# A change to a kernel

A Trainium2 kernel in raw Bass. Each change is traced through the code before it is run; then its result is given, and at the end why.

## The inputs

From the reference program:

~~~python
kernel_name = 'mk_seq_preln_d2_jaxref_r8_4c7b14'
~~~

The reference program's inputs, by name, type and shape:

~~~text
L0_attn_z: float32 [4, 1024, 128]
L0_attn_W_qkv: float32 [384, 128]
L0_ffn_w_gate: float32 [352, 128]
L0_ffn_w_up: float32 [352, 128]
L0_ffn_w_down: float32 [128, 352]
L1_attn_w_qkv: float32 [384, 128]
L1_attn_w_out: float32 [128, 128]
L1_attn_b_out: float32 [128]
L1_ffn_router_w: float32 [128, 8]
L1_ffn_w1: float32 [8, 128, 512]
L1_ffn_w2: float32 [8, 512, 128]
L1_ffn_bias: float32 [1, 1, 128]
~~~

## The kernel

This version passes the check below. Parts that the changes do not touch are left out, as marked.

~~~python
from contextlib import ExitStack
import numpy as np
import concourse.bass as bass
from concourse import mybir
F32 = mybir.dt.float32
BF16 = mybir.dt.bfloat16
I32 = mybir.dt.int32
U32 = mybir.dt.uint32
ALU = mybir.AluOpType
ACT = mybir.ActivationFunctionType
AX = mybir.AxisListType
B, N, D = 4, 1024, 128
H, DH = 16, 8
P = 128
TOK = B * N
T = TOK // P
TB = N // P
CH = 512
NCH = TOK // CH
TC = CH // P
HG = 4
G = B * H // HG
VW = 32
PARTS = 3
KR = PARTS * PARTS * DH
SCALE = float(DH) ** -0.5
I = 352
FC = [(0, 128), (128, 128), (256, 96)]
QB = 16
E = 8
# ... lines 31 to 36 stand in the diff
NUDGE = 1.0 - 2.0 ** -24
MASKED = -1.0e30
class Chain:
    def __init__(self, engine, sem):
        self.engine, self.sem, self.n = engine, sem, 0
    def inc(self, instruction):
        self.n += 1
        instruction.then_inc(self.sem, 1)
        return self.n
    def link(self, instruction):
        self.engine.wait_ge(self.sem, self.inc(instruction))
def bc(ap, n):
    return ap.unsqueeze(2).broadcast_to([ap.shape[0], ap.shape[1], n])
class Program:
    def __init__(self, nc, ctx):
        self.nc, self.ctx = nc, ctx
        self.X = ctx.enter_context(nc.sbuf_tensor("X", [P, T, D], F32))
        self.ident = ctx.enter_context(nc.sbuf_tensor("ident", [P, P], F32))
        self.identb = ctx.enter_context(nc.sbuf_tensor("identb", [P, P], BF16))
        self.maskb = ctx.enter_context(nc.sbuf_tensor("maskb", [P, P], BF16))
        self.qs = nc.dram_tensor("q_parts", [PARTS, B * D, N], BF16, kind="Internal").ap()
# ... lines 58 to 63 stand in the diff
    with ExitStack() as c:
        raw0 = c.enter_context(nc.sbuf_tensor("raw0", [P, 3, D], F32))
        raw1 = c.enter_context(nc.sbuf_tensor("raw1", [P, 3, D], F32))
        raww = c.enter_context(nc.sbuf_tensor("raww", [P, D], F32))
        ps = [c.enter_context(nc.psum_tensor(f"ps_w{i}", [P, CH], F32)) for i in range(3)]
        s_x = c.enter_context(nc.semaphore("x_loaded"))
        s_w = c.enter_context(nc.semaphore("weights_loaded"))
        s_c = c.enter_context(nc.semaphore("constants_made"))
        s_t = c.enter_context(nc.semaphore("weights_turned"))
        s_e = c.enter_context(nc.semaphore("weights_kept"))
        block = c.enter_context(nc.Block())
        @block.sync
        def _(sp):
            for t, w in ((raw0, wqkv0), (raw1, wqkv1)):
                sp.dma_start(t[:, :, :], w.rearrange("(t p) d -> p t d", p=P)).then_inc(s_w, 16)
            sp.dma_start(raww[:, :], wout).then_inc(s_w, 16)
            xv = x.rearrange("b (t p) d -> p (b t) d", p=P)
            for b in range(B):
                sp.dma_start(p.X[:, b * TB:(b + 1) * TB, :], xv[:, b * TB:(b + 1) * TB, :]).then_inc(s_x, 16)
            sp.wait_ge(s_x, 16 * B)
        @block.gpsimd
        def _(pool):
            ch = Chain(pool, s_c)
            ch.inc(pool.memset(p.ident[:, :], 0.0))
            ch.inc(pool.memset(p.identb[:, :], 0.0))
            ch.link(pool.memset(p.maskb[:, :], MASKED))
            for m in (p.ident, p.identb):
                ch.inc(pool.affine_select(out=m[:, :], in_=m[:, :], compare_op=ALU.not_equal, fill=1.0,
                                          base=0, pattern=[[-1, P]], channel_multiplier=1))
            ch.inc(pool.affine_select(out=p.maskb[:, :], in_=p.maskb[:, :], compare_op=ALU.is_gt, fill=0.0,
                                      base=0, pattern=[[-1, P]], channel_multiplier=1))
        @block.tensor
        def _(pe):
            pe.wait_ge(s_c, 6)
            pe.wait_ge(s_w, 48)
            for k, raw in enumerate((raw0, raw1)):
                for t in range(3):
                    last = pe.transpose(ps[k][:, t * P:(t + 1) * P], raw[:, t, :], p.ident[:, :])
                last.then_inc(s_t, 1)
            pe.transpose(ps[2][:, 0:P], raww[:, :], p.ident[:, :]).then_inc(s_t, 1)
        @block.scalar
        def _(act):
            act.wait_ge(s_t, 1)
            act.activation(p.w0[:, :, :].rearrange("p c (h d) -> p c h d", d=DH),
                           ps[0][:, 0:3 * D].rearrange("p (h c d) -> p c h d", c=3, d=DH), ACT.Copy).then_inc(s_e, 1)
            act.wait_ge(s_t, 2)
            act.activation(p.w1[:, 0:3, :], ps[1][:, 0:3 * D].rearrange("p (c e) -> p c e", c=3), ACT.Copy).then_inc(s_e, 1)
            act.wait_ge(s_e, 2)
            for k in range(2):
                src = p.w1[:, k, :].rearrange("p (a two) -> p a two", two=2)
                dst = p.w1[:, 3 + k, :].rearrange("p (a two) -> p a two", two=2)
                act.activation(dst[:, :, 0:1], src[:, :, 1:2], ACT.Copy).then_inc(s_e, 1)
                act.activation(dst[:, :, 1:2], src[:, :, 0:1], ACT.Copy).then_inc(s_e, 1)
            act.wait_ge(s_t, 3)
            act.activation(p.wo[:, :], ps[2][:, 0:P], ACT.Copy).then_inc(s_e, 1)
def norm_steps(p, dve, ch, stats, mv, rstd, out, s_std):
# ... lines 120 to 126 left out
    at = ch.n
    dve.wait_ge(s_std, 1)
    ch.link(dve.reciprocal(rstd[:, :], rstd[:, :]))
    first = ch.n + 1
# ... lines 131 to 136 left out
def norm_sqrt(act, sem, at, rstd, s_std):
    act.wait_ge(sem, at)
    act.activation(rstd[:, :], rstd[:, :], ACT.Sqrt).then_inc(s_std, 1)
def project_phase(p, w, rotary):
# ... lines 141 to 143 left out
    with ExitStack() as c:
        def sb(name, shape, dt=F32):
            return c.enter_context(nc.sbuf_tensor(tag + name, shape, dt))
        def sem(name):
            return c.enter_context(nc.semaphore(name))
        stats, mv, rstd = sb("stats", [P, T, 6]), sb("mv", [P, T, 2]), sb("rstd", [P, T])
        xn, xt = sb("xn", [P, T, D]), sb("xt", [P, TOK])
# ... lines 151 to 156 left out
        psT = [c.enter_context(nc.psum_tensor(tag + f"psT{i}", [P, CH], F32)) for i in range(2)]
        psQ = [c.enter_context(nc.psum_tensor(tag + f"psQ{i}", [P, CH], F32)) for i in range(4)]
        psV = [c.enter_context(nc.psum_tensor(tag + f"psV{i}", [P, CH], F32)) for i in range(2)]
        s_std, s_d = sem("std_taken"), sem("dve_steps")
# ... lines 161 to 165 left out
        s_st = [sem(f"parts_stored{i}") for i in range(2)]
        s_sv = [sem(f"v_stored{i}") for i in range(2)]
        block = c.enter_context(nc.Block())
# ... lines 169 to 171 left out
        def _(pe):
            for t in range(T):
                pe.wait_ge(s_d, NORM_OUT + t)
                if t % TC == 0 and t >= 2 * TC:
                    pe.wait_ge(s_xt, t // TC - 1)
# ... lines 177 to 198 left out
        def _(act):
            norm_sqrt(act, s_d, NORM_AT, rstd, s_std)
            for ci in range(NCH):
                act.wait_ge(s_tr, ci + 1)
                act.activation(xt[:, ci * CH:(ci + 1) * CH], psT[ci % 2][:, :], ACT.Copy).then_inc(s_xt, 1)
            for u, (ci, k) in enumerate(units):
                b = u % 2
                if u >= 2:
                    act.wait_ge(s_st[b], 16 * PARTS * (u // 2))
# ... lines 208 to 226 left out
        def _(pool):
            for i in range(2):
                pool.memset(vb[:, i, :, :, :], 0.0).then_inc(s_pad, 1)
            pool.wait_ge(s_pad, 2)
            for i in range(2):
                pool.memset(vb[:, i, :, :, DH:DH + 1], 1.0).then_inc(s_pad, 1)
        @block.vector
        def _(dve):
# ... lines 235 to 238 left out
            for u, (ci, k) in enumerate(units):
                b = u % 2
                src = psQ[2 * b][:, :]
                if k >= 2:
                    dve.wait_ge(s_q, u + 1)
                    at = ci * CH % N
                    ch.inc(dve.tensor_tensor(rot[:, b, :], psQ[2 * b][:, :], tab[:, 0, at:at + CH], ALU.mult))
                    ch.link(dve.tensor_tensor(rot2[:, b, :], psQ[2 * b + 1][:, :], tab[:, 1, at:at + CH], ALU.mult))
                    dve.tensor_tensor(rot[:, b, :], rot[:, b, :], rot2[:, b, :], ALU.add).then_inc(s_rot, 1)
# ... lines 248 to 254 left out
        def _(sp):
# ... lines 256 to 258 left out
            for ci in range(NCH):
                b, at = ci * CH // N, ci * CH % N
                for k in range(kinds):
                    u = ci * kinds + k
                    sp.wait_ge(s_fin, u + 1)
                    for j in range(PARTS):
                        sp.dma_start(dst[k][j, b * D:(b + 1) * D, at:at + CH],
                                     part[:, u % 2, j, :]).then_inc(s_st[u % 2], 16)
# ... lines 267 to 271 left out
            for i in range(2):
                sp.wait_ge(s_st[i], 16 * PARTS * len(units) // 2)
                sp.wait_ge(s_sv[i], 16 * HG * NCH // 2)
def load_stack(eng, dst, src, g, queries, sem, then=None):
    rows = src.rearrange("a (g h d) n -> a g h d n", h=HG, d=DH)
    n = 0
    for i in range(PARTS):
        for j in range(PARTS):
            at = (i * PARTS + j) * DH
            eng.dma_start(dst[at:at + DH, :, :],
                          rows[i if queries else j, g, :, :, :].rearrange("h d n -> d h n")).then_inc(sem, 16)
# ... lines 283 to 285 left out
def softmax_phase(p, O):
# ... lines 287 to 291 left out
    MMS = HG * TB * 2
    LEAD = 2 * HG
    with ExitStack() as c:
        def sb(name, shape, dt=F32):
            return c.enter_context(nc.sbuf_tensor(name, shape, dt))
        def sem(name):
            return c.enter_context(nc.semaphore(name))
        q = [sb(f"q{i}", [P, HG, N], BF16) for i in range(SETS)]
# ... lines 300 to 305 stand in the diff
        shp = sb("shift_parts", [HG * TB, PARTS, P], BF16)
        psS = [c.enter_context(nc.psum_tensor(f"psS{i}", [P, 2, CH], F32)) for i in range(2)]
        psM = [c.enter_context(nc.psum_tensor(f"psM{i}", [P, CH], F32)) for i in range(3)]
        psO = c.enter_context(nc.psum_tensor("psO", [P, CH], F32))
        s_ld = [sem(f"stacks_loaded{i}") for i in range(SETS)]
        s_sh = sem("shift_loaded")
        s_one = sem("ones_rows")
        s_s, s_e = sem("scores_made"), sem("exps_done")
        s_av, s_ev = sem("quads_summed"), sem("sums_kept")
# ... lines 315 to 320 stand in the diff
        assert TURN == 1
        @block.tensor
        def _(pe):
            pe.wait_ge(s_one, 2 * SETS)
            pe.sem_inc(s_av, 2)
            def max_mm(st, m, base):
                pe.wait_ge(s_r, base + (m if m > 2 else min(m + 1, 2)))
                pe.matmul(psM[m % 3][:, :], q[st][:, m // (2 * TB), m // 2 % TB * P:(m // 2 % TB + 1) * P],
                          k[st][:, m // (2 * TB), m % 2 * CH:(m % 2 + 1) * CH],
                          start=True, stop=True).then_inc(s_m, 1)
            assert MMS == 2 * UNITS
            def max_turn(count):
                pe.wait_ge(s_mc, count)
                pe.transpose(psM[TURN][0:HG * TB, 0:P], nm[:, :], p.ident[:, :]).then_inc(s_m, 1)
# ... lines 335 to 342 left out
            def exp_group(gi, st, following, ahead, loaded=None):
                for u in range(UNITS):
# ... lines 345 to 354 left out
                    if quad < QUADS - 1:
                        turn = [(following, LEAD + 2 * u + n, (gi + 1) * READS) for n in range(2) if following is not None]
                    else:
                        if h == 0 and ahead is not None:
                            pe.wait_ge(s_ld[ahead], loaded)
                        turn = [(ahead, m, (gi + 2) * READS) for m in ((0, 1), (2,), (3,), (4,))[h] if ahead is not None]
                    for x in turn[:1]:
                        max_mm(*x)
                    if u >= HG and h in (1, 2):
                        before = quad - 1
                        if h == 1:
                            pe.wait_ge(s_e, gi * UNITS + (quad * HG + 2))
                            if before % (TB // 2) == 0:
                                pe.wait_ge(s_ev, gi * 2 + (before // (TB // 2) + 1))
# ... lines 369 to 394 left out
        def _(act):
            act.sem_inc(s_e, 2)
            act.sem_inc(s_ev, 1)
            def keep(gi, cq):
                act.wait_ge(s_av, gi * QUADS + ((cq + 1) * (TB // 2) + 2))
# ... lines 400 to 417 left out
        def _(dve):
            dve.sem_inc(s_r, 2)
            def group(g, first=False):
                if not first:
                    dve.wait_ge(s_mc, g)
                for m in range(MMS):
                    dve.wait_ge(s_m, g * READS + (m + 1))
                    dve.tensor_reduce(mh[:, m // 2, m % 2:m % 2 + 1], psM[m % 3][:, :], AX.X, ALU.max).then_inc(s_r, 1)
                dve.wait_ge(s_r, g * READS + (MMS + 2))
                dve.tensor_reduce(nm[:, :], mh[:, :, :], AX.X, ALU.max, negate=True).then_inc(s_mc, 1)
# ... lines 428 to 436 left out
                dve.wait_ge(s_shp, g * 3 + 2)
                dve.tensor_tensor(shp[:, 2, :], ra[:, :], shp[:, 1, :], ALU.subtract).then_inc(s_shp, 1)
            group(0, True)
            with dve.Fori(0, G - 1) as i:
                group(i + 1)
        @block.gpsimd
        def _(pool):
# ... lines 444 to 449 stand in the diff
                load_stack(sp, q[st], p.qs, g, True, s_ld[st])
                load_stack(sp, k[st], p.ks, g, False, s_ld[st])
                sp.dma_start(v[st][:, :, :], p.vs[g, :, :].rearrange("(t q) w -> q t w", q=P)).then_inc(s_ld[st], 16)
            def shift(st, g):
                sp.wait_ge(s_shp, g * 3 + 3)
                for j in range(PARTS):
                    sp.dma_start(q[st][KR + j:KR + j + 1, :, :].rearrange("o h (t n) -> o (h t) n", t=TB),
# ... lines 457 to 474 left out
def causal_phase(p, O, den):
# ... lines 476 to 489 left out
    at = {s: n for n, s in enumerate(seq)}
# ... lines 491 to 493 left out
    with ExitStack() as c:
        def sb(name, shape, dt=F32):
            return c.enter_context(nc.sbuf_tensor(name, shape, dt))
        def sem(name):
            return c.enter_context(nc.semaphore(name))
# ... lines 499 to 509 left out
        block = c.enter_context(nc.Block())
# ... lines 511 to 513 left out
        def _(pool):
            for i in range(2):
                for st in stacks:
                    pool.memset(st[i][:, :, :], 0.0).then_inc(s_z, 1)
        @block.tensor
        def _(pe):
            pe.sem_inc(s_av, 2)
# ... lines 521 to 530 left out
            def group(st, gi, loaded):
                q, k, qr, kr = (s[st] for s in stacks)
                pe.wait_ge(s_ld[st], loaded)
                for u, (kind, x, y) in enumerate(seq):
# ... lines 535 to 552 left out
                    if u in summed:
                        n, half = summed[u]
                        if half == 0:
                            pe.wait_ge(s_e, gi * U + (at["num", n, HG - 1] + 3))
# ... lines 557 to 563 left out
        def _(act):
            act.sem_inc(s_e, 2)
            def group(gi):
                for u, (kind, x, y) in enumerate(seq):
                    if kind == "num" and y == 0:
                        act.wait_ge(s_av, gi * QUADS + (x + 1))
                    if kind == "den":
                        act.wait_ge(s_ds, gi * NDEN + (x * TB + y + 1))
                    act.wait_ge(s_s, gi * U + (u + 1))
                    if kind == "den":
                        act.activation(ex[y % 2][:, :, :], psS[u % 3][:, :, :], ACT.Exp, scale=SCALE).then_inc(s_e, 1)
                    else:
                        a = first_column(pairs[x][0], 2 * pairs[x][1])
                        act.activation(pr[x % 2][:, y, :, a:CH], psS[u % 3][:, :, a:CH], ACT.Exp,
                                       scale=SCALE).then_inc(s_e, 1)
            with act.Fori(0, G) as i:
                group(i)
        @block.vector
        def _(dve):
# ... lines 583 to 604 left out
        def _(sp):
            def load(st, g):
                for s, src, queries in zip(stacks, (p.qs, p.ks, p.qr, p.kr), (True, False, True, False)):
                    load_stack(sp, s[st], src, g, queries, s_ld[st])
                sp.dma_start(v[st][:, :, :], p.vs[g, :, :].rearrange("(t q) w -> q t w", q=P)).then_inc(s_ld[st], 16)
            for s in range(2):
                sp.wait_ge(s_z, 4 * s + 4)
                load(s, s)
            with sp.Fori(0, G // 2 - 1) as i:
                for s in range(2):
                    sp.wait_ge(s_av, i * (2 * QUADS) + ((s + 1) * QUADS + 2))
                    load(s, i * 2 + (s + 2))
def turned_sums(pe, p, O, t, bank):
    for hg in range(HG):
        ins = pe.transpose(bank[:, hg * P:(hg + 1) * P], O[:, t // TB * HG + hg, t % TB * P:(t % TB + 1) * P],
                           p.ident[:, :])
    return ins
def merge0_phase(p, O):
    nc = p.nc
    RING = 4
    with ExitStack() as c:
# ... lines 626 to 628 left out
        s_t = c.enter_context(nc.semaphore("sums_turned"))
        s_d = c.enter_context(nc.semaphore("dve_steps"))
        s_y = c.enter_context(nc.semaphore("sums_divided"))
        block = c.enter_context(nc.Block())
        @block.tensor
        def _(pe):
            for t in range(T):
                if t >= RING:
                    pe.wait_ge(s_y, t - RING + 1)
                turned_sums(pe, p, O, t, ps[t % RING]).then_inc(s_t, 1)
        @block.vector
        def _(dve):
            ch = Chain(dve, s_d)
            for t0 in range(0, T, 2):
                for t in (t0, t0 + 1):
                    dve.wait_ge(s_t, t + 1)
                    v = ps[t % RING][:, :].rearrange("p (h w) -> p h w", w=VW)
                    n = ch.inc(dve.reciprocal(rd[:, t % RING, :], v[:, :, DH]))
                dve.wait_ge(s_d, n)
                for t in (t0, t0 + 1):
                    v = ps[t % RING][:, :].rearrange("p (h w) -> p h w", w=VW)
                    dve.tensor_tensor(y[:, t % RING, :, :], v[:, :, 0:DH], bc(rd[:, t % RING, :], DH),
                                      ALU.mult).then_inc(s_y, 1)
                dve.wait_ge(s_y, t0 + 2)
                for t in (t0, t0 + 1):
                    ch.inc(dve.tensor_tensor(p.X[:, t, :], p.X[:, t, :],
                                             y[:, t % RING, :, :].rearrange("p h d -> p (h d)"), ALU.add))
def quantise(dve, ch, v, amax, rs, magic):
    ch.link(dve.tensor_reduce(amax, v, AX.X, ALU.max, apply_absolute_value=True))
# ... lines 658 to 666 left out
def ffn_phase(p, w_gate, w_up, w_down):
# ... lines 668 to 670 left out
    with ExitStack() as c:
        def sb(name, shape, dt=F32):
            return c.enter_context(nc.sbuf_tensor(name, shape, dt))
        def sem(name):
            return c.enter_context(nc.semaphore(name))
        stats, mv, rstd = sb("f_stats", [P, T, 6]), sb("f_mv", [P, T, 2]), sb("f_rstd", [P, T])
        xn, xt = sb("f_xn", [P, T, D]), sb("f_xt", [P, TOK])
# ... lines 678 to 685 left out
        ht = sb("f_ht", [P, 2, 3, P])
        psT = [c.enter_context(nc.psum_tensor(f"f_psT{i}", [P, CH], F32)) for i in range(2)]
# ... lines 688 to 690 left out
        s_w, s_z = sem("ffn_weights_loaded"), sem("tails_cleared")
        s_d, s_std = sem("dve_steps"), sem("std_taken")
        s_wt, s_wk = sem("weights_turned"), sem("weights_kept")
        s_tr, s_xt = sem("xq_turned"), sem("xt_kept")
        s_g, s_act, s_h = sem("gate_up_made"), sem("gates_done"), sem("hidden_made")
        s_ht, s_hk, s_dn, s_x = sem("hidden_turned"), sem("hidden_kept"), sem("down_made"), sem("x_added")
        block = c.enter_context(nc.Block())
# ... lines 698 to 706 left out
        def _(sp):
            sp.wait_ge(s_z, 2)
            for k, w in enumerate((w_gate, w_up)):
                sp.dma_start(raw[:, 3 * k:3 * k + 2, :], w[0:2 * P, :].rearrange("(t q) d -> q t d", q=P)).then_inc(s_w, 16)
                sp.dma_start(raw[0:FC[2][1], 3 * k + 2, :], w[2 * P:I, :]).then_inc(s_w, 16)
            sp.dma_start(rawd[:, :], w_down).then_inc(s_w, 16)
        @block.gpsimd
        def _(pool):
            for k in range(2):
                pool.memset(raw[:, 3 * k + 2, :], 0.0).then_inc(s_z, 1)
        @block.vector
        def _(dve):
# ... lines 719 to 757 left out
        def _(act):
# ... lines 759 to 786 left out
        def _(pe):
# ... lines 788 to 796 left out
            for t in range(T):
                if t % XC == 0:
                    pe.wait_ge(s_d, xq_count(t // XC))
                if t % TC == 0 and t >= 2 * TC:
                    pe.wait_ge(s_xt, t // TC - 1)
# ... lines 802 to 805 left out
            pe.wait_ge(s_xt, NCH)
            def down(n):
                pe.wait_ge(s_d, hq_count(n))
                for i in range(HC + 1):
# ... lines 810 to 816 left out
                    if i >= 1:
                        t = n * HC + i - 1
                        pe.wait_ge(s_hk, 2 * (t + 1))
                        if t >= 2:
                            pe.wait_ge(s_x, t - 1)
# ... lines 822 to 825 left out
            for n in range(T // HC + 1):
                if n < T // HC:
                    for t in range(n * HC, (n + 1) * HC):
                        if t >= 2:
                            pe.wait_ge(s_h, t - 1)
                        pe.matmul(psG[t % 2][:, 0:I], xt[:, t * P:(t + 1) * P], wg[:, 0, :], start=True, stop=True)
                        pe.matmul(psU[t % 2][:, 0:I], xt[:, t * P:(t + 1) * P], wg[:, 1, :], start=True,
                                  stop=True).then_inc(s_g, 1)
                if n >= 1:
                    down(n - 1)
def merge1_phase(p, O, den, b_out):
    nc = p.nc
    RING = 2
    with ExitStack() as c:
# ... lines 840 to 842 left out
        bias = c.enter_context(nc.sbuf_tensor("m1_bias", [P, D], F32))
        psO = [c.enter_context(nc.psum_tensor(f"m1_psO{i}", [P, CH], F32)) for i in range(RING)]
        psY = [c.enter_context(nc.psum_tensor(f"m1_psY{i}", [P, CH], F32)) for i in range(RING)]
        psX = [c.enter_context(nc.psum_tensor(f"m1_psX{i}", [P, CH], F32)) for i in range(RING)]
        s_b = c.enter_context(nc.semaphore("bias_loaded"))
        s_t = c.enter_context(nc.semaphore("sums_turned"))
        s_d = c.enter_context(nc.semaphore("dve_start"))
        s_y = c.enter_context(nc.semaphore("sums_divided"))
        s_yt = c.enter_context(nc.semaphore("quotients_turned"))
        s_yk = c.enter_context(nc.semaphore("quotients_kept"))
        s_o = c.enter_context(nc.semaphore("out_made"))
        s_x = c.enter_context(nc.semaphore("x_added"))
        block = c.enter_context(nc.Block())
        @block.sync
        def _(sp):
            sp.dma_start(bias[:, :], b_out.unsqueeze(0).broadcast_to([P, D])).then_inc(s_b, 16)
        @block.vector
        def _(dve):
            dve.reciprocal(rd[:, :], den[:, :]).then_inc(s_d, 1)
            dve.wait_ge(s_b, 16)
            dve.tensor_tensor(p.X[:, :, :], p.X[:, :, :], bias[:, :].unsqueeze(1).broadcast_to([P, T, D]),
                              ALU.add).then_inc(s_d, 1)
            dve.wait_ge(s_d, 2)
            rv = rd[:, :].rearrange("p (b a t h) -> p b t a h", b=B, a=HG, t=TB)
            def add_out(ci):
                dve.wait_ge(s_o, ci + 1)
                xs = p.X[:, ci * TC:(ci + 1) * TC, :].rearrange("p t d -> p (t d)")
                dve.tensor_tensor(xs, xs, psX[ci % RING][:, :], ALU.add).then_inc(s_x, 1)
            for t in range(T):
                dve.wait_ge(s_t, t + 1)
                r = rv[:, t // TB, t % TB, :, :].unsqueeze(3).broadcast_to([P, HG, HG, DH])
                dve.tensor_tensor(y[:, t, :].rearrange("p (a h d) -> p a h d", a=HG, d=DH),
                                  psO[t % RING][:, :].rearrange("p (a h w) -> p a h w", a=HG, w=VW)[:, :, :, 0:DH], r,
                                  ALU.mult).then_inc(s_y, 1)
# ... lines 877 to 881 left out
        def _(act):
            for ci in range(NCH):
                act.wait_ge(s_yt, ci + 1)
                if ci >= RING:
                    act.wait_ge(s_o, ci - RING + 1)
                act.activation(yt[:, ci % RING, :], psY[ci % RING][:, :], ACT.Copy).then_inc(s_yk, 1)
        @block.tensor
        def _(pe):
            def finish(ci):
                pe.wait_ge(s_y, (ci + 1) * TC)
                if ci >= RING:
                    pe.wait_ge(s_yk, ci - RING + 1)
# ... lines 894 to 896 left out
                pe.wait_ge(s_yk, ci + 1)
                if ci >= RING:
                    pe.wait_ge(s_x, ci - RING + 1)
                for i in range(TC):
                    ins = pe.matmul(psX[ci % RING][:, i * P:(i + 1) * P], yt[:, ci % RING, i * P:(i + 1) * P],
                                    p.wo[:, :], start=True, stop=True)
                ins.then_inc(s_o, 1)
            for t in range(T):
                if t >= RING:
                    pe.wait_ge(s_y, t - RING + 1)
                turned_sums(pe, p, O, t, psO[t % RING]).then_inc(s_t, 1)
# ... lines 908 to 914 stand in the diff
        def sb(name, shape, dt=F32):
            return c.enter_context(nc.sbuf_tensor(name, shape, dt))
# ... lines 917 to 923 stand in the diff
        ids = sb("r_ids", [P, E])
        top = sb("r_top", [P, T])
        ex = sb("r_ex", [P, T, E])
        total = sb("r_total", [P, T])
        best = sb("r_best", [P, T, 8])
        which = sb("r_which", [P, T, 8], U32)
# ... lines 930 to 935 stand in the diff
        s_d, s_std, s_c, s_w = sem("dve_steps"), sem("std_taken"), sem("constants_made"), sem("router_loaded")
        s_tr, s_xt, s_l, s_ex = sem("xn_turned"), sem("xt_kept"), sem("logits_made"), sem("exps_done")
        s_hot, s_pos = sem("choices_made"), sem("positions_made")
        block = c.enter_context(nc.Block())
        @block.sync
        def _(sp):
            sp.dma_start(rw[:, :], router).then_inc(s_w, 16)
        @block.gpsimd
        def _(pool):
            ch = Chain(pool, s_c)
            ch.inc(pool.memset(ones[:, :], 1.0))
            ch.inc(pool.memset(tri[:, :], 1.0))
            ch.link(pool.iota(ids_i[:, :], pattern=[[1, E]], base=0, channel_multiplier=0))
            ch.inc(pool.tensor_copy(ids[:, :], ids_i[:, :]))
            ch.inc(pool.affine_select(out=tri[:, :], in_=tri[:, :], compare_op=ALU.is_gt, fill=0.0,
                                      base=0, pattern=[[1, P]], channel_multiplier=-1))
        @block.tensor
        def _(pe):
            for t in range(T):
                pe.wait_ge(s_d, NORM_OUT + t)
                if t % TC == 0 and t >= 2 * TC:
                    pe.wait_ge(s_xt, t // TC - 1)
                ins = pe.transpose(psT[t // TC % 2][:, t % TC * P:(t % TC + 1) * P], xn[:, t, :], p.ident[:, :])
                if t % TC == TC - 1:
                    ins.then_inc(s_tr, 1)
            pe.wait_ge(s_w, 16)
            pe.wait_ge(s_xt, NCH)
            for t in range(T):
                ins = pe.matmul(psL[:, t * E:(t + 1) * E], xt[:, t * P:(t + 1) * P], rw[:, :], start=True, stop=True)
            ins.then_inc(s_l, 1)
            pe.wait_ge(s_hot, 1)
            pe.wait_ge(s_c, 5)
            pe.matmul(psP[:, :], tri[:, :], hot[:, :, :, :].rearrange("p k t e -> p (k t e)"), start=True, stop=False)
            pe.matmul(psP[:, :], ones[:, :], before[:, :, :, :].rearrange("p k t e -> p (k t e)"), start=False,
                      stop=True).then_inc(s_pos, 1)
        @block.scalar
        def _(act):
            norm_sqrt(act, s_d, NORM_AT, rstd, s_std)
            for ci in range(NCH):
                act.wait_ge(s_tr, ci + 1)
                act.activation(xt[:, ci * CH:(ci + 1) * CH], psT[ci % 2][:, :], ACT.Copy).then_inc(s_xt, 1)
            act.wait_ge(s_d, 3 * T + 2 + 2)
            act.activation(ex[:, :, :], ex[:, :, :], ACT.Exp).then_inc(s_ex, 1)
        @block.vector
        def _(dve):
# ... lines 981 to 992 left out
            dve.wait_ge(s_d, ch.n)
            for t in range(T):
                ch.inc(dve.max_index(which[:, t, :], best[:, t, :], ex[:, t, :]))
            dve.wait_ge(s_d, ch.n)
            ch.link(dve.tensor_copy(whichf[:, :, :], which[:, :, 0:2].rearrange("p t k -> p k t")))
            dve.wait_ge(s_c, 5)
            for k in range(2):
                ch.inc(dve.tensor_tensor(hot[:, k, :, :], ids[:, :].unsqueeze(1).broadcast_to([P, T, E]),
                                         bc(whichf[:, k, :], E), ALU.is_equal))
            ch.link(dve.memset(before[:, :, 0, :], 0.0))
            for t in range(1, T):
# ... lines 1004 to 1020 stand in the diff
        def sem(name):
# ... lines 1022 to 1104 stand in the diff
        p = Program(nc, ctx)
        p.w0 = ctx.enter_context(nc.sbuf_tensor("w0", [P, 3, D], F32))
        p.w1 = ctx.enter_context(nc.sbuf_tensor("w1", [P, 5, D], F32))
        p.wo = ctx.enter_context(nc.sbuf_tensor("wo", [P, D], F32))
        load_phase(p, z, w_qkv0, w_qkv1, w_out, p.w0, p.w1)
        project_phase(p, p.w0, None)
        with ExitStack() as c:
            O = c.enter_context(nc.sbuf_tensor("sums0", [P, G, N], F32))
            softmax_phase(p, O)
            merge0_phase(p, O)
        ffn_phase(p, w_gate, w_up, w_down)
        project_phase(p, p.w1, (cos, sin))
        with ExitStack() as c:
            O = c.enter_context(nc.sbuf_tensor("sums1", [P, G, N], F32))
            den = c.enter_context(nc.sbuf_tensor("den", [P, G * HG * TB], F32))
# ... lines 1120 to 1129 stand in the diff
    ang = np.arange(N, dtype=np.float32)[:, None] * theta.astype(np.float32)
    c, s = np.cos(ang).astype(np.float32), np.sin(ang).astype(np.float32)
    cos = np.repeat(c, 2, axis=1)
    sin = np.stack([s, -s], axis=2).reshape(N, DH)
    return (np.ascontiguousarray(np.tile(cos, (1, H)).T), np.ascontiguousarray(np.tile(sin, (1, H)).T))
_INS = ['L0_attn_z', 'L0_attn_W_qkv', 'L0_ffn_w_gate', 'L0_ffn_w_up', 'L0_ffn_w_down', 'L1_attn_w_qkv',
        'L1_attn_w_out', 'L1_attn_b_out', 'L1_ffn_router_w', 'L1_ffn_w1', 'L1_ffn_w2', 'L1_ffn_bias']
# ... lines 1137 to 1143 left out
    ins = [nc.dram_tensor(n, a.shape, mybir.dt.from_np(a.dtype), kind="ExternalInput").ap() for n, a in arrays.items()]
# ... lines 1145 to 1148 left out
~~~

## The check

Each version is built for the chip and then run in the instruction-level simulator with its race detector on. The run must end, and the outputs must be finite and agree with the reference within bounds. A version can fail by a data race, a semaphore race, a deadlock, NaN or inf, wrong values, a read of memory that it has not written, or a refusal by the build. The simulator fills memory that was never written with NaN and refuses most reads of bytes that still belong to an earlier tile. The race detector takes semaphore waits and drains, with what follows from them, as order. Queue order serves between TensorE's matmuls and transposes, except in the row-tile case below; on another engine it does not order a compute instruction's write after an earlier compute instruction's read, whatever the distance. It also counts as data races, when nothing orders them, two engines on one PSUM bank and 32-partition quadrant, reads included; two matmuls from different row tiles of one tiling mode into one bank and quadrant; and two Pool instructions in which different Q7 cores both read or both write the same 16 partitions, the cores being counted from each operand's start partition. A wait on an engine's compute instruction covers its earlier compute instructions. Most reads of SBUF or PSUM bytes last written under another tensor's name are refused, padding included.

## Change 1, to the kernel above

~~~diff
--- before.py
+++ after.py
@@ -31,6 +31,7 @@
 F = 512
 FE = F // P
 CAP = TOK // E
+SLOTS = 2 * E * CAP
 EPS = 1e-5
 EXP_BITS = 0x7F800000
 HALF_MAGIC = 1.5 * 2.0 ** 22
@@ -58,6 +59,8 @@
         self.ks = nc.dram_tensor("k_parts", [PARTS, B * D, N], BF16, kind="Internal").ap()
         self.qr = nc.dram_tensor("q_rot_parts", [PARTS, B * D, N], BF16, kind="Internal").ap()
         self.kr = nc.dram_tensor("k_rot_parts", [PARTS, B * D, N], BF16, kind="Internal").ap()
+        self.taken = nc.dram_tensor("tokens_taken", [SLOTS, D], F32, kind="Internal").ap()
+        self.made = nc.dram_tensor("tokens_made", [SLOTS, D], F32, kind="Internal").ap()
         self.vs = nc.dram_tensor("v_padded", [G, N, HG * VW], F32, kind="Internal").ap()
 def load_phase(p, x, wqkv0, wqkv1, wout, w0, w1):
     nc = p.nc
@@ -300,6 +303,7 @@
         k = [sb(f"k{i}", [P, HG, N], BF16) for i in range(SETS)]
         v = [sb(f"v{i}", [P, TB, HG * VW]) for i in range(SETS)]
         pr = [sb(f"probs{i}", [P, HG, 2, CH]) for i in range(2)]
+        zeros = sb("zeros", [P, 2, N])
         mh = sb("max_of_halves", [P, HG * TB, 2])
         nm = sb("negated_max", [P, HG * TB])
         ra = sb("rest_of_max", [HG * TB, P])
@@ -315,6 +319,7 @@
         s_m, s_r = sem("max_scores_made"), sem("max_scores_read")
         s_mc = sem("max_small_steps")
         s_shp = sem("shift_parts_made")
+        s_zm, s_zs = sem("zeros_made"), sem("zeros_stored")
         block = c.enter_context(nc.Block())
         READS = MMS + 1
         TURN = MMS % 3
@@ -444,6 +449,12 @@
             for i in range(SETS):
                 pool.memset(k[i][:, :, :], 1.0).then_inc(s_one, 1)
                 pool.memset(q[i][:, :, :], 0.0).then_inc(s_one, 1)
+            pool.memset(zeros[:, :, :], 0.0).then_inc(s_zm, 1)
+            pool.wait_ge(s_zm, 1)
+            rows = p.taken.rearrange("(a p b) d -> a p (b d)", a=4, p=P)
+            for i in range(4):
+                pool.dma_start(rows[i, :, :], zeros[:, :, :].rearrange("p a n -> p (a n)")).then_inc(s_zs, 16)
+            pool.wait_ge(s_zs, 64)
         @block.sync
         def _(sp):
             def load(st, g):
@@ -908,7 +919,7 @@
                 if t % TC == TC - 1 and t >= TC:
                     finish(t // TC - 1)
             finish(NCH - 1)
-def route_phase(p, xt, gates, router):
+def route_phase(p, xn, slots, weights, router):
     nc = p.nc
     TE = T * E
     with ExitStack() as c:
@@ -917,7 +928,7 @@
         def sem(name):
             return c.enter_context(nc.semaphore(name))
         stats, mv, rstd = sb("r_stats", [P, T, 6]), sb("r_mv", [P, T, 2]), sb("r_rstd", [P, T])
-        xn = sb("r_xn", [P, T, D])
+        xt = sb("r_xt", [P, TOK])
         rw = sb("r_w", [P, E])
         tri, ones = sb("r_tri", [P, P]), sb("r_ones", [P, P])
         ids_i = sb("r_ids_i", [P, E], I32)
@@ -930,6 +941,8 @@
         whichf = sb("r_whichf", [P, 2, T])
         hot = sb("r_hot", [P, 2, T, E])
         before = sb("r_before", [P, 2, T, E])
+        pos = sb("r_pos", [P, 2, T])
+        full = sb("r_full", [P, 2, T])
         psT = [c.enter_context(nc.psum_tensor(f"r_psT{i}", [P, CH], F32)) for i in range(2)]
         psL = c.enter_context(nc.psum_tensor("r_psL", [P, CH], F32))
         psP = c.enter_context(nc.psum_tensor("r_psP", [P, CH], F32))
@@ -1004,17 +1017,19 @@
                 ch.link(dve.tensor_tensor(before[:, :, t, :], before[:, :, t - 1, :], hot[:, :, t - 1, :], ALU.add))
             dve.engine_nop().then_inc(s_hot, 1)
             dve.wait_ge(s_pos, 1)
-            pos = psP[:, :].rearrange("p (k t e) -> p k t e", k=2, e=E)
-            for k in range(2):
-                ch.inc(dve.scalar_tensor_tensor(out=hot[:, k, :, :], in0=pos[:, k, :, :], scalar=float(CAP),
-                                                in1=hot[:, k, :, :], op0=ALU.is_lt, op1=ALU.mult))
-            dve.wait_ge(s_d, ch.n)
-            for k in range(2):
-                ch.inc(dve.tensor_tensor(hot[:, k, :, :], hot[:, k, :, :], bc(best[:, :, k], E), ALU.mult))
-            dve.wait_ge(s_d, ch.n)
-            ch.inc(dve.tensor_tensor(gates[:, :, :], hot[:, 0, :, :], hot[:, 1, :, :], ALU.add))
-def expert_phase(p, xt, gates, w1, w2, bias, out):
+            ch.link(dve.tensor_tensor(hot[:, :, :, :].rearrange("p k t e -> p (k t e)"), psP[:, :],
+                                      hot[:, :, :, :].rearrange("p k t e -> p (k t e)"), ALU.mult))
+            ch.link(dve.tensor_reduce(pos[:, :, :], hot[:, :, :, :], AX.X, ALU.add))
+            ch.inc(dve.tensor_scalar(full[:, :, :], pos[:, :, :], float(CAP), float(4 * SLOTS), ALU.is_ge, ALU.mult))
+            ch.inc(dve.tensor_scalar(whichf[:, 0, :], whichf[:, 0, :], float(CAP), None, ALU.mult))
+            ch.link(dve.tensor_scalar(whichf[:, 1, :], whichf[:, 1, :], float(CAP), float(E * CAP), ALU.mult, ALU.add))
+            ch.link(dve.tensor_tensor(pos[:, :, :], pos[:, :, :], full[:, :, :], ALU.add))
+            ch.link(dve.tensor_tensor(pos[:, :, :], pos[:, :, :], whichf[:, :, :], ALU.add))
+            ch.inc(dve.tensor_copy(slots[:, :, :], pos[:, :, :]))
+            ch.inc(dve.tensor_copy(weights[:, :, :], best[:, :, 0:2].rearrange("p t k -> p k t")))
+def expert_phase(p, xn, slots, weights, w1, w2, bias, out):
     nc = p.nc
+    NS = 2 * E
     with ExitStack() as c:
         def sb(name, shape, dt=F32):
             return c.enter_context(nc.sbuf_tensor(name, shape, dt))
@@ -1022,83 +1037,180 @@
             return c.enter_context(nc.semaphore(name))
         a = [sb(f"e_w1_{i}", [P, F]) for i in range(2)]
         w = [sb(f"e_w2_{i}", [P, FE, D]) for i in range(2)]
-        ht = sb("e_ht", [P, 2, FE, CH])
+        xe = [sb(f"e_x{i}", [P, TC, D]) for i in range(2)]
+        xet = [sb(f"e_xt{i}", [P, CAP]) for i in range(2)]
+        ht = [sb(f"e_ht{i}", [P, FE, CAP]) for i in range(2)]
+        ye = [sb(f"e_y{i}", [P, TC, D]) for i in range(2)]
+        back = sb("e_back", [P, 2, T, D])
         bt = sb("e_bias", [P, D])
+        psT = [c.enter_context(nc.psum_tensor(f"e_psT{i}", [P, CH], F32)) for i in range(2)]
         psH = [c.enter_context(nc.psum_tensor(f"e_psH{i}", [P, 2, CH], F32)) for i in range(2)]
         psY = [c.enter_context(nc.psum_tensor(f"e_psY{i}", [P, CH], F32)) for i in range(2)]
+        s_sc = [sem(f"tokens_sent{k}") for k in range(2)]
         s_w = [sem(f"expert_loaded{i}") for i in range(2)]
-        s_b, s_bx = sem("bias_loaded"), sem("bias_added")
-        s_h, s_g, s_y, s_x, s_o = sem("hidden_made"), sem("gelu_done"), sem("y_made"), sem("x_added"), sem("stored")
+        s_xl = [sem(f"group_loaded{i}") for i in range(2)]
+        s_t, s_xk = sem("group_turned"), sem("group_kept")
+        s_h, s_g = sem("hidden_made"), sem("gelu_done")
+        s_y, s_yk = sem("y_made"), sem("y_kept")
+        s_st = [sem(f"y_stored{i}") for i in range(2)]
+        s_cl = sem("back_cleared")
+        s_bk = [sem(f"choice_back{k}_{h}") for k in range(2) for h in range(2)]
+        s_b, s_x, s_o = sem("bias_loaded"), sem("x_added"), sem("stored")
         block = c.enter_context(nc.Block())
+        @block.gpsimd
+        def _(pool):
+            for k in range(2):
+                for t in range(T):
+                    pool.indirect_dma_start(p.taken[:, :], bass.IndirectOffsetOnAxis(ap=slots[:, k, t:t + 1], axis=0),
+                                            xn[:, t, :], None, bounds_check=SLOTS - 1,
+                                            oob_is_err=False).then_inc(s_sc[k], 16)
+            pool.memset(back[:, :, :, :], 0.0).then_inc(s_cl, 1)
+            pool.wait_ge(s_cl, 1)
+            for k in range(2):
+                for i in range(2):
+                    pool.wait_ge(s_st[i], 16 * (E // 2) * (k + 1))
+                for t in range(T):
+                    pool.indirect_dma_start(back[:, k, t, :], None, p.made[:, :],
+                                            bass.IndirectOffsetOnAxis(ap=slots[:, k, t:t + 1], axis=0),
+                                            bounds_check=SLOTS - 1, oob_is_err=False
+                                            ).then_inc(s_bk[2 * k + t // (T // 2)], 16)
         @block.sync
         def _(sp):
-            def load(st, e):
+            sp.dma_start(bt[:, :], bias.rearrange("a b d -> (a b) d").broadcast_to([P, D])).then_inc(s_b, 16)
+            def load(st, s, e):
                 sp.dma_start(a[st][:, :], w1[e, :, :]).then_inc(s_w[st], 16)
                 sp.dma_start(w[st][:, :, :], w2[e, :, :].rearrange("(f q) d -> q f d", q=P)).then_inc(s_w[st], 16)
-            load(0, 0)
-            load(1, 1)
-            sp.dma_start(bt[:, :], bias.rearrange("a b d -> (a b) d").broadcast_to([P, D])).then_inc(s_b, 16)
-            with sp.Fori(0, E // 2 - 1) as i:
-                for s in range(2):
-                    sp.wait_ge(s_y, i * (2 * NCH) + ((s + 1) * NCH + 2))
-                    load(s, i * 2 + (s + 2))
-            sp.wait_ge(s_x, E * T + 8)
+                sp.dma_start(xe[st][:, :, :], p.taken[bass.ds(s * CAP, CAP), :].rearrange("(t q) d -> q t d", q=P)
+                             ).then_inc(s_xl[st], 16)
+            def store(st, s):
+                sp.wait_ge(s_yk, s + 1)
+                sp.dma_start(p.made[bass.ds(s * CAP, CAP), :].rearrange("(t q) d -> q t d", q=P),
+                             ye[st][:, :, :]).then_inc(s_st[st], 16)
+            for k in range(2):
+                sp.wait_ge(s_sc[k], 16 * T)
+                if k == 0:
+                    load(0, 0, 0)
+                    load(1, 1, 1)
+                with sp.Fori(0, E // 2) as i:
+                    for st in range(2):
+                        if k == 1:
+                            sp.wait_ge(s_y, i * 2 + (E + st - 1))
+                            load(st, i * 2 + (E + st), i * 2 + st)
+                            store(st, i * 2 + (E + st - 2))
+                        else:
+                            pass
+                if k == 0:
+                    with sp.Fori(0, E // 2 - 1) as i:
+                        for st in range(2):
+                            sp.wait_ge(s_y, i * 2 + (st + 1))
+                            load(st, i * 2 + (st + 2), i * 2 + (st + 2))
+                            store(st, i * 2 + st)
+            store(0, NS - 2)
+            store(1, NS - 1)
             ov = out.rearrange("b (t p) d -> p (b t) d", p=P)
-            for b in range(B):
-                sp.dma_start(ov[:, b * TB:(b + 1) * TB, :], p.X[:, b * TB:(b + 1) * TB, :]).then_inc(s_o, 16)
-            sp.wait_ge(s_o, 16 * B)
+            for h in range(2):
+                sp.wait_ge(s_x, 1 + T + (h + 1) * (T // 2))
+                sp.dma_start(ov[:, h * (T // 2):(h + 1) * (T // 2), :],
+                             p.X[:, h * (T // 2):(h + 1) * (T // 2), :]).then_inc(s_o, 16)
+            sp.wait_ge(s_o, 32)
         @block.tensor
         def _(pe):
-            pe.sem_inc(s_y, 2)
-            def down(st, ci, base):
-                pe.wait_ge(s_g, base * 2 + (2 * ci + 2 + 2))
-                pe.wait_ge(s_x, base * TC + (ci * TC + 4))
-                for i in range(TC):
+            def turn(st, s, loads, first=False):
+                pe.wait_ge(s_xl[st], loads * 16)
+                if not first:
+                    pe.wait_ge(s_xk, s - 1)
+                for t in range(TC):
+                    ins = pe.transpose(psT[st][:, t * P:(t + 1) * P], xe[st][:, t, :], p.ident[:, :])
+                ins.then_inc(s_t, 1)
+            def hidden(st, s, loads):
+                pe.wait_ge(s_w[st], loads * 32)
+                pe.wait_ge(s_xk, s + 1)
+                for f2 in range(2):
+                    pe.wait_ge(s_g, s * 2 + (f2 + 1))
+                    for f in range(2):
+                        at = (2 * f2 + f) * P
+                        ins = pe.matmul(psH[f2][:, f, :], a[st][:, at:at + P], xet[st][:, :], start=True, stop=True)
+                    ins.then_inc(s_h, 1)
+            def down(st, s, first=False):
+                pe.wait_ge(s_g, s * 2 + 4)
+                if not first:
+                    pe.wait_ge(s_yk, s - 1)
+                for t in range(TC):
                     for f in range(FE):
-                        ins = pe.matmul(psY[ci % 2][:, i * P:(i + 1) * P], ht[:, ci % 2, f, i * P:(i + 1) * P],
+                        ins = pe.matmul(psY[st][:, t * P:(t + 1) * P], ht[st][:, f, t * P:(t + 1) * P],
                                         w[st][:, f, :], start=(f == 0), stop=(f == FE - 1))
                 ins.then_inc(s_y, 1)
-            with pe.Fori(0, E // 2) as i2:
-                for s in range(2):
-                    base = i2 * (2 * NCH) + s * NCH
-                    pe.wait_ge(s_w[s], i2 * 32 + 32)
-                    for ci in range(NCH):
-                        for f2 in range(2):
-                            pe.wait_ge(s_g, base * 2 + (2 * ci + f2 + 1))
-                            for f in range(2):
-                                at = (2 * f2 + f) * P
-                                ins = pe.matmul(psH[f2][:, f, :], a[s][:, at:at + P], xt[:, ci * CH:(ci + 1) * CH],
-                                                start=True, stop=True)
-                            ins.then_inc(s_h, 1)
-                        if ci >= 1:
-                            down(s, ci - 1, base)
-                    down(s, NCH - 1, base)
+            turn(0, 0, 1, True)
+            turn(1, 1, 1, True)
+            hidden(0, 0, 1)
+            turn(0, 2, 2)
+            hidden(1, 1, 1)
+            down(0, 0, True)
+            turn(1, 3, 2)
+            hidden(0, 2, 2)
+            down(1, 1, True)
+            with pe.Fori(2, NS // 2) as i:
+                turn(0, i * 2, i + 1)
+                hidden(1, i * 2 - 1, i)
+                down(0, i * 2 - 2)
+                turn(1, i * 2 + 1, i + 1)
+                hidden(0, i * 2, i + 1)
+                down(1, i * 2 - 1)
+            hidden(1, NS - 1, NS // 2)
+            down(0, NS - 2)
+            down(1, NS - 1)
         @block.scalar
         def _(act):
             act.sem_inc(s_g, 2)
-            with act.Fori(0, E) as e:
-                for ci in range(NCH):
-                    act.wait_ge(s_y, e * NCH + (ci + 1))
-                    for f2 in range(2):
-                        act.wait_ge(s_h, e * (2 * NCH) + (2 * ci + f2 + 1))
-                        act.activation(ht[:, ci % 2, 2 * f2:2 * f2 + 2, :], psH[f2][:, :, :],
-                                       ACT.Gelu_apprx_tanh).then_inc(s_g, 1)
+            def gelu(st, s, first=False):
+                if not first:
+                    act.wait_ge(s_y, s - 1)
+                for f2 in range(2):
+                    act.wait_ge(s_h, s * 2 + (f2 + 1))
+                    act.activation(ht[st][:, 2 * f2:2 * f2 + 2, :], psH[f2][:, :, :],
+                                   ACT.Gelu_apprx_tanh).then_inc(s_g, 1)
+            gelu(0, 0, True)
+            gelu(1, 1, True)
+            with act.Fori(1, NS // 2) as i:
+                for st in range(2):
+                    gelu(st, i * 2 + st)
         @block.vector
         def _(dve):
+            def keep_x(st, s, first=False):
+                dve.wait_ge(s_t, s + 1)
+                if not first:
+                    dve.wait_ge(s_h, s * 2 - 2)
+                dve.tensor_copy(xet[st][:, :], psT[st][:, :]).then_inc(s_xk, 1)
+            def keep_y(st, s, stores=None):
+                dve.wait_ge(s_y, s + 1)
+                if stores is not None:
+                    dve.wait_ge(s_st[st], stores * 16)
+                dve.tensor_copy(ye[st][:, :, :].rearrange("p t d -> p (t d)"), psY[st][:, :]).then_inc(s_yk, 1)
             dve.wait_ge(s_b, 16)
             dve.tensor_tensor(p.X[:, :, :], p.X[:, :, :], bt[:, :].unsqueeze(1).broadcast_to([P, T, D]),
-                              ALU.add).then_inc(s_bx, 1)
-            dve.wait_ge(s_bx, 1)
-            dve.sem_inc(s_x, 8)
-            with dve.Fori(0, E) as e:
+                              ALU.add).then_inc(s_x, 1)
+            keep_x(0, 0, True)
+            keep_x(1, 1, True)
+            keep_x(0, 2)
+            keep_y(0, 0)
+            keep_x(1, 3)
+            keep_y(1, 1)
+            with dve.Fori(2, NS // 2) as i:
+                for st in range(2):
+                    keep_x(st, i * 2 + st)
+                    keep_y(st, i * 2 + (st - 2), i - 1)
+            keep_y(0, NS - 2, NS // 2 - 1)
+            keep_y(1, NS - 1, NS // 2 - 1)
+            for k in range(2):
                 for t in range(T):
-                    ci = t // TC
-                    if t % TC == 0:
-                        dve.wait_ge(s_y, e * NCH + (ci + 1 + 2))
-                        dve.wait_ge(s_x, e * T + (t + 4))
-                    dve.scalar_tensor_tensor(out=p.X[:, t, :], in0=psY[ci % 2][:, t % TC * P:(t % TC + 1) * P],
-                                             scalar=gates[:, t, bass.ds(e, 1)], in1=p.X[:, t, :],
-                                             op0=ALU.mult, op1=ALU.add).then_inc(s_x, 1)
+                    if t % (T // 2) == 0:
+                        dve.wait_ge(s_bk[2 * k + t // (T // 2)], 16 * (T // 2))
+                    if k == 0 and t == 0:
+                        dve.wait_ge(s_x, 1)
+                    if k == 1 and t == 0:
+                        dve.wait_ge(s_x, 1 + T)
+                    dve.scalar_tensor_tensor(out=p.X[:, t, :], in0=back[:, k, t, :], scalar=weights[:, k, t:t + 1],
+                                             in1=p.X[:, t, :], op0=ALU.mult, op1=ALU.add).then_inc(s_x, 1)
 def build(nc, ins, outs):
     (z, w_qkv0, w_gate, w_up, w_down, w_qkv1, w_out, b_out, router, w1, w2, bias, cos, sin) = ins
     with ExitStack() as ctx:
@@ -1120,10 +1232,11 @@
             causal_phase(p, O, den)
             merge1_phase(p, O, den, b_out)
         with ExitStack() as c:
-            xt = c.enter_context(nc.sbuf_tensor("tokens_turned", [P, TOK], F32))
-            gates = c.enter_context(nc.sbuf_tensor("gates", [P, T, E], F32))
-            route_phase(p, xt, gates, router)
-            expert_phase(p, xt, gates, w1, w2, bias, outs[0])
+            xn = c.enter_context(nc.sbuf_tensor("tokens_normed", [P, T, D], F32))
+            slots = c.enter_context(nc.sbuf_tensor("slots", [P, 2, T], U32))
+            weights = c.enter_context(nc.sbuf_tensor("weights", [P, 2, T], F32))
+            route_phase(p, xn, slots, weights, router)
+            expert_phase(p, xn, slots, weights, w1, w2, bias, outs[0])
 def rotary_tables():
     i = np.arange(DH // 2, dtype=np.float32)
     theta = np.float32(10000.0) ** (np.float32(-2.0) * (i - np.float32(1.0)) / np.float32(DH))
~~~

### Trace

1. Hunks in order.
 - Constants: `SLOTS = 2 * E * CAP`, with CAP = 4096 // 8 = 512, so 8192.
 - `Program`: DRAM tensors `tokens_taken` and `tokens_made`, each [8192, 128] F32.
 - `softmax_phase`: SBUF `zeros` [P, 2, N], semaphores `s_zm` and `s_zs`, and on Pool a memset plus four DMAs into `p.taken`.
 - `route_phase` signature and buffers: `xn` comes from outside, `xt` becomes local, `pos` and `full` are new.
 - `route_phase` end: positions become slot numbers in `slots` (U32), and `weights` replaces `gates`.
 - `expert_phase`: rewritten around 16 groups s = 0..15, with parity buffers `a`, `w`, `xe`, `xet`, `ht`, `ye`, plus `back`, `psT`, `psH`, `psY` and semaphores `s_sc`, `s_w`, `s_xl`, `s_t`, `s_xk`, `s_h`, `s_g`, `s_y`, `s_yk`, `s_st`, `s_cl`, `s_bk`, `s_x`, `s_o`.
 - `build`: allocates `tokens_normed`, `slots` and `weights`, and calls both phases with them.

2. Zero fill of `p.taken`. The view `"(a p b) d -> a p (b d)"` with a = 4 and p = 128 gives b = 16, so each row is 16 * 128 = 2048 floats; `zeros` holds 2 * 1024 = 2048 floats per partition. The shapes match. Is `zeros` read before it is written? `pool.wait_ge(s_zm, 1)` stands between them, and `pool.wait_ge(s_zs, 64)` waits for all four DMAs at 16 each. The scatters come several blocks later, so the fill is ordered first.

3. Space. In the softmax phase `zeros` adds 8 KiB beside `sums0` (64 KiB), `X` (16), two `probs` (32) and the stacks. The count `SETS` is in a left-out line. With two sets, q and k take 32 KiB and v 8, near 170 KiB in all against about 208 usable. In the expert phase `X` and `xn` are 16 KiB each, `back` is 2 * 32 * 128 * 4 = 32 KiB, the two `ht` are 16 KiB, and the rest is small. PSUM there is 2 + 2 * 2 + 2 = 8 banks, exactly the eight available.

4. Routing arithmetic. `hot * psP` leaves the chosen expert's count, and the reduce over E gives `pos` [P, 2, T]. A position at or over 512 gets 4 * 8192 = 32768 added, which is beyond `SLOTS - 1` and is skipped. `whichf[:, 0]` becomes e * 512, and `whichf[:, 1]` becomes e * 512 + 4096. The two `inc`s before the `link` are covered, because a wait on a later instruction of the engine covers earlier ones. The multiply reads one PSUM operand, `psP`, and one SBUF operand, so the rule of one PSUM input for VectorE is kept. `psP` is read after `dve.wait_ge(s_pos, 1)`. Slots are integers below 2^24 and so exact in fp32.

5. Scatter and gather on Pool. Each scatter writes 128 distinct rows of `p.taken`, since each kept slot belongs to one token of one choice; 32 per choice give `s_sc[k]` = 512 = 16 * T. Indirect DMA from GpSimd is the legal path. `back` is cleared and `s_cl` waited before the gathers, so skipped rows hold zero and not NaN. Choice 0's gathers wait for `s_st[i]` at 64, four stores per parity, which are groups 0..7. Group loads for choice 0 read rows 0..4095 while choice-1 scatters write 4096..8191; these are disjoint.

6. SP counts. For k = 0 it waits `s_sc[0]` at 512, then `load(0, 0, 0)` and `load(1, 1, 1)`: `s_w[0]` = `s_w[1]` = 32 and `s_xl[0]` = `s_xl[1]` = 16. The next `Fori(0, 4)` does nothing for k = 0. Then `Fori(0, 3)`:
 - i = 0, st = 0: `sp.wait_ge(s_y, i * 2 + (st + 1))` is `s_y` >= 1, then `load(0, 2, 2)`, then store of group 0.
 - i = 1, st = 0: `s_y` >= 3, then load 4.
 - i = 2, st = 1: `s_y` >= 6, then load 7, store 5.
For k = 1, i = 0, st = 0 waits `s_y` >= 7, loads group 8 and stores 6; i = 3, st = 1 waits 14, loads 15 and stores 13. The final stores are 14 and 15. Each load of s thus needs `s_y` >= s - 1, that is, `down` of group s - 2 finished. That protects `a`, `w` and `xe` of that parity.

7. PE from the start:
 - `turn(0, 0, 1, True)`: `s_xl[0]` >= 16, met. `s_t` = 1.
 - `turn(1, 1, 1, True)`: `s_xl[1]` >= 16, met. `s_t` = 2.
 - `hidden(0, 0, 1)`: `s_w[0]` >= 32, met; `s_xk` >= 1, met by `keep_x(0, 0, True)`; `s_g` >= 1 and 2, met by `act.sem_inc(s_g, 2)`. `s_h` = 2.
 - `turn(0, 2, 2)`: `pe.wait_ge(s_xl[st], loads * 16)` is `s_xl[0]` >= 32.
Who brings `s_xl[0]` from 16 to 32? Only the third DMA of `load(0, 2, 2)` does, and by step 6 SP issues it after `s_y` >= 1.

8. Who brings `s_y` to 1? The only increment is `ins.then_inc(s_y, 1)` at the end of `down`. The first such call is `down(0, 0, True)`, on PE after `turn(0, 2, 2)` and `hidden(1, 1, 1)`. Could a seed lift it, as the replaced code did? That code had `pe.sem_inc(s_y, 2)`; the diff removes it, and the new blocks hold only `act.sem_inc(s_g, 2)`. Could PE pass the blocked wait? The PE stream takes its waits in order; the Trainium skill's TensorE page allows only an LDWEIGHTS to be pulled ahead, and matmuls stay in program order. So PE waits for SP and SP waits for PE.

9. The other engines at that moment. ACT runs `gelu(0, 0, True)`, reaching `s_g` = 4, then blocks in `gelu(1, 1, True)` at `s_h` >= 3, which PE must give. VectorE has kept groups 0 and 1 and blocks in `keep_x(0, 2)` at `s_t` >= 3. Pool finishes its scatters and clear, then waits for `s_st`, which stands at 0. None of them increments `s_xl` or `s_y`, so nothing breaks the ring.

10. Does the steady loop repeat the pattern? At i = 2, `turn(0, 4, 3)` needs load 4, hence `s_y` >= 3, hence `down(0, 2)`, which stands two calls later in the same trip. The single-buffered `xe`, `a` and `w` share one load whose release is `down`, while the turn runs ahead of it, so the ring is inherent in the schedule.

11. Weighing. Layout, space, routing and the Pool traffic closed, and no fault met earlier in the run was found. The ring of steps 7 and 8 is met on every schedule, with no dependence on data: PE at `s_xl[0]` >= 32 and SP at `s_y` >= 1. A race report on the dynamic DRAM rows would be only a possibility, since the rows are disjoint. The forecast is a hang in `expert_phase` before the third group is loaded.

Verdict before the run: it deadlocks (chance of passing: 2 in 100).

### Result

The version deadlocked.

~~~text
DeadlockException: Deadlock detected!
simulate(): machine quiescent with 7 timeline(s) still parked — deadlock:
  Core 0: PE waits for SP, SP waits for PE.
  The program has branches, so an instruction said to be still to come may never run.
  Core 0: PE is stuck at I-10110 (EventSemaphore, just before kernel.py:1123): group_loaded0 (Sem204) is 16 and must be >= 32. SP I-9981 (DMACopy, kernel.py:1083) would add 16, but comes 4 instructions after I-10610, where SP is stuck; 1 more instruction would add to it.
  Core 0: SP is stuck at I-10610 (FusedRegOps, just before kernel.py:1081): y_made (Sem210) is 0 and must be >= 1. PE I-10139 (Matmult, kernel.py:1140) would add 1, but comes 25 instructions after I-10110, where PE is stuck; 5 more instructions would add to it.
  Core 0: ACT is stuck at I-10330 (Activation, kernel.py:1170): hidden_made (Sem208) is 2 and must be >= 3. PE I-10119 (Matmult, kernel.py:1132) would add 1, but comes 7 instructions after I-10110, where PE is stuck; 9 more instructions would add to it.
  Core 0: DVE is stuck at I-10377 (EventSemaphore, just before kernel.py:1183): group_turned (Sem206) is 2 and must be >= 3. PE I-10114 (Matmult, kernel.py:1123) would add 1, but comes 4 instructions after I-10110, where PE is stuck; 3 more instructions would add to it.
  Core 0: PL is stuck at I-9745 (EventSemaphore, just before kernel.py:1073): y_stored0 (Sem212) is 0 and must be >= 64. SP I-9989 (DMACopy, kernel.py:1087) would add 16, but comes 6 instructions after I-10610, where SP is stuck; 2 more instructions would add to it.
~~~

## Trying a fix

Steps 7, 8 and 10 found it: PE at `group_loaded0` 16 of 32, SP at `y_made` 0 of 1. `xe` is free after its turn, so its load should wait for `s_t`; only the weights need `s_y`. Both SP loops carry the slip.

~~~diff
--- before.py
+++ after.py
@@ -1078,9 +1078,13 @@
         def _(sp):
             sp.dma_start(bt[:, :], bias.rearrange("a b d -> (a b) d").broadcast_to([P, D])).then_inc(s_b, 16)
-            def load(st, s, e):
+            def load(st, s, e, first=False):
+                if not first:
+                    sp.wait_ge(s_t, s - 1)
+                sp.dma_start(xe[st][:, :, :], p.taken[bass.ds(s * CAP, CAP), :].rearrange("(t q) d -> q t d", q=P)
+                             ).then_inc(s_xl[st], 16)
+                if not first:
+                    sp.wait_ge(s_y, s - 1)
                 sp.dma_start(a[st][:, :], w1[e, :, :]).then_inc(s_w[st], 16)
                 sp.dma_start(w[st][:, :, :], w2[e, :, :].rearrange("(f q) d -> q f d", q=P)).then_inc(s_w[st], 16)
-                sp.dma_start(xe[st][:, :, :], p.taken[bass.ds(s * CAP, CAP), :].rearrange("(t q) d -> q t d", q=P)
-                             ).then_inc(s_xl[st], 16)
             def store(st, s):
                 sp.wait_ge(s_yk, s + 1)
@@ -1090,10 +1094,9 @@
                 sp.wait_ge(s_sc[k], 16 * T)
                 if k == 0:
-                    load(0, 0, 0)
-                    load(1, 1, 1)
+                    load(0, 0, 0, True)
+                    load(1, 1, 1, True)
                 with sp.Fori(0, E // 2) as i:
                     for st in range(2):
                         if k == 1:
-                            sp.wait_ge(s_y, i * 2 + (E + st - 1))
                             load(st, i * 2 + (E + st), i * 2 + st)
                             store(st, i * 2 + (E + st - 2))
@@ -1103,5 +1106,4 @@
                     with sp.Fori(0, E // 2 - 1) as i:
                         for st in range(2):
-                            sp.wait_ge(s_y, i * 2 + (st + 1))
                             load(st, i * 2 + (st + 2), i * 2 + (st + 2))
                             store(st, i * 2 + st)
~~~

Group s now loads `xe` after turn s - 2, and its weights after `down` of s - 2, which PE issues before `hidden` of s. SP's store of s - 2 precedes the `xe` load of s + 1, and PE issues that `down` before turn s + 1, so no ring remains. Each buffer is still guarded. The open risk is a fault hidden behind the hang: the unordered indirect DMAs, if the detector takes whole tensors, or wrong values. Chance of passing: 76 in 100.

The patched version passed the check.

The pass confirms the ring is gone with PE's early turns kept; it was not run on a chip. The patch cures the fault, but a narrower limit stays: SP sends the `xe` load of s + 1 only after the `s_y` wait of the load of s and the store of s - 2, so that load cannot overlap `down` of s - 2. That is more order than `xe` needs, not a fault. Of the weights only `w` needs `s_y`: `a` is last read by `hidden`, so its wait on `s_y` is safe but later than it must be. The race report the forecast feared did not appear.

## Why change 1 failed

The rule comes from the code: two streams hang when each one's wait can be met only by an increment that stands behind the other's unmet wait. Before the change PE issued every `down` of an expert before it waited for the weights of the next expert in that buffer, so the release preceded the need. A chip would hang too (not run): the Trainium skill's page on debugging hangs lists unsatisfiable semaphore waits as a cause.

The trace in hindsight. The forecast was right. Steps 6 to 8 decided it, and step 9's parked values also match the message: `s_h` 2 against 3, `s_t` 2 against 3, `s_st[0]` 0 against 64.

Step 10 is false in "The single-buffered `xe`, `a` and `w`": each is built with `for i in range(2)`, two buffers, one per parity. Its ring at i = 2 recounts correctly. Its close, "so the ring is inherent in the schedule", is too strong: the patched version leaves the PE order and the buffers as they are and changes only SP's waits and the order of its loads.

Step 3 guessed two sets, since `SETS` stands in a left-out line; the run got past that phase. Step 5's "Each scatter writes 128 distinct rows" is an upper bound: by step 4 a token whose position is at or over 512 is skipped, so a scatter writes at most 128 rows. Step 11 left a race report on the dynamic DRAM rows as possible; the deadlock did not settle it, and the patched version, with those rows addressed as before, drew none.

To carry over. When a loop is software-pipelined so that one stage runs ahead, check for each prefetch DMA that its wait covers the last reader of that buffer, and that the producer of that count does not stand behind the consumer of the prefetch, on the same engine or through the waits of other engines.
